# A change to a kernel

A Trainium2 kernel in Tile for eight cores. Each change is traced through the code before it is run; then its result is given, and at the end why.

## The inputs

From the reference program:

~~~python
kernel_name = 'mk_prb_d1_jaxref_r4_f7141c'
~~~

The reference program's inputs, by name, type and shape, before any split over the cores:

~~~text
L0_attn_input_tensor: bfloat16 [8, 512, 256]
L0_attn_ln_gamma: bfloat16 [256]
L0_attn_ln_beta: bfloat16 [256]
L0_attn_W_in: bfloat16 [256, 1160]
L0_attn_b_in: bfloat16 [1160]
L0_attn_A_log: bfloat16 [8]
L0_attn_D_skip: bfloat16 [8]
L0_attn_dt_bias: bfloat16 [8]
L0_attn_W_out: bfloat16 [512, 256]
L0_attn_b_out: bfloat16 [256]
L0_ffn_Wq: bfloat16 [256, 256]
L0_ffn_bq: bfloat16 [256]
L0_ffn_Wk: bfloat16 [256, 256]
L0_ffn_bk: bfloat16 [256]
L0_ffn_Wv: bfloat16 [256, 256]
L0_ffn_bv: bfloat16 [256]
L0_ffn_Wo: bfloat16 [256, 256]
L0_ffn_bo: bfloat16 [256]
L0_ffn_router_w: bfloat16 [256, 1]
L0_ffn_router_b: bfloat16 [1]
L0_ffn_W1: bfloat16 [4, 256, 1024]
L0_ffn_b1: bfloat16 [4, 1024]
L0_ffn_W2: bfloat16 [4, 1024, 256]
L0_ffn_b2: bfloat16 [4, 256]
L0_ffn_ln1_g: bfloat16 [256]
L0_ffn_ln1_b: bfloat16 [256]
L0_ffn_ln2_g: bfloat16 [256]
L0_ffn_ln2_b: bfloat16 [256]
~~~

## The kernel

This version passes the check below.

~~~python
from concourse import bass, mybir
from concourse.bass import MemoryType
from concourse.libnrt import PhysicalAddress, physical_to_logical_core_id
from concourse.replica_groups import get_dma_mask_from_physical
BF = mybir.dt.bfloat16
F32 = mybir.dt.float32
F16 = mybir.dt.float16
I32 = mybir.dt.int32
ACT = mybir.ActivationFunctionType
OP = mybir.AluOpType
AX = mybir.AxisListType
EPS = 1e-5
def input_shard_spec():
    return {"L0_attn_input_tensor": (("core_a", "core_b", "hbm"), None, None)}
def bc(ap, dim, n):
    s = list(ap.shape)
    return ap.unsqueeze(dim).broadcast_to(s[:dim] + [n] + s[dim:])
def to_rank0(arm):
    rank = arm.logical % 8
    chip = arm.pa.phys - arm.pa.phys % 8
    (dst,) = [c for c in range(chip, chip + 8) if physical_to_logical_core_id(c, arm.node_id_4) == arm.logical - rank]
    pa = PhysicalAddress.from_phys(dst, node_id=arm.node_id_4)
    return rank, pa, (0xFFFF if rank == 0 else get_dma_mask_from_physical(arm.pa.phys, dst))
def kernel(tc, ins, outs):
    nc = tc.nc
    V, S, T, G = nc.vector, nc.scalar, nc.tensor, nc.gpsimd
    A = {k[8:]: v for k, v in ins.items() if k.startswith("L0_attn_")}
    F = {k[7:]: v for k, v in ins.items() if k.startswith("L0_ffn_")}
    x_in = A["input_tensor"]
    pid = nc.partition_id(engines=[mybir.EngineType.SP, mybir.EngineType.Pool])
    import contextlib
    es = contextlib.ExitStack()
    with es:
        cst = es.enter_context(tc.tile_pool(name="cst", bufs=1))
        sm = es.enter_context(tc.tile_pool(name="sm", bufs=2))
        hp = es.enter_context(tc.tile_pool(name="hp", bufs=2))
        es_m = contextlib.ExitStack()
        es_a = contextlib.ExitStack()
        pha = es_a.enter_context(tc.tile_pool(name="pha", bufs=1))
        wk = es_a.enter_context(tc.tile_pool(name="wk", bufs=2))
        def ct(shape, dt, name):
            return cst.tile(shape, dt, name=name, tag=name)
        def at(shape, dt, name):
            return pha.tile(shape, dt, name=name, tag=name)
        one_bf = ct([128, 128], BF, "one_bf")
        V.memset(one_bf[:], 1.0)
        ident = ct([128, 128], BF, "ident")
        G.affine_select(out=ident[:], in_=one_bf[:], pattern=[[-1, 128]], compare_op=OP.is_equal, fill=0.0, base=0, channel_multiplier=1)
        hm = ct([128, 8], F32, "hm")
        V.memset(hm[:], 1.0)
        G.affine_select(out=hm[:], in_=hm[:], pattern=[[-16, 8]], compare_op=OP.is_ge, fill=0.0, base=0, channel_multiplier=1)
        G.affine_select(out=hm[:], in_=hm[:], pattern=[[16, 8]], compare_op=OP.is_ge, fill=0.0, base=15, channel_multiplier=-1)
        hmx = ct([128, 2], F32, "hmx")
        nhalf = ct([128, 8], F32, "nhalf")
        V.memset(nhalf[:], -0.5)
        epst = ct([128, 1], F32, "epst")
        V.memset(epst[:], EPS)
        eidx = ct([128, 4, 2], F32, "eidx")
        for e in range(4):
            G.memset(eidx[:, e, :], float(e))
        x_sb = ct([128, 4, 256], BF, "x_sb")
        def load_w(name, src, eng, kd, n):
            t = (at if name in ("win", "wq", "wkk", "wv", "wout") else ct)([128, kd, n], BF, name)
            eng.dma_start(out=t[:], in_=src.rearrange("(k p) n -> p k n", p=128))
            return t
        vr = ct([8, 128], BF, "vr")
        def row(r, src, n):
            nc.sync.dma_start(out=vr[r:r + n, :], in_=src.rearrange("(r c) -> r c", c=128))
        def bcast(name, src, n):
            t = ct([128, n], BF, name)
            nc.sync.dma_start(out=t[:], in_=bc(src, 0, 128))
            return t
        for tb in range(4):
            (nc.sync if tb % 2 == 0 else nc.scalar).dma_start(out=x_sb[:, tb, :], in_=x_in[0, tb * 128:(tb + 1) * 128, :])
        wq = load_w("wq", F["Wq"][:, :], nc.scalar, 2, 256)
        wkk = load_w("wkk", F["Wk"][:, :], nc.scalar, 2, 256)
        row(4, F["bq"][:], 2)
        row(6, F["bk"][:], 2)
        row(0, A["ln_gamma"][:], 2)
        row(2, A["ln_beta"][:], 2)
        win = at([128, 2, 1160], BF, "win")
        nc.sync.dma_start(out=win[:, :, 1024:1160], in_=A["W_in"][:, 1024:1160].rearrange("(k p) n -> p k n", p=128))
        vrb = ct([2, 128], BF, "vrb")
        nc.sync.dma_start(out=vrb[0:1, :], in_=A["b_in"][1024:1152].unsqueeze(0))
        nc.sync.dma_start(out=vrb[1:2, 0:64], in_=A["b_in"][1088:1152].unsqueeze(0))
        nc.sync.dma_start(out=vrb[1:2, 64:128], in_=A["b_in"][1024:1088].unsqueeze(0))
        dtb_b = bcast("dtb_b", A["dt_bias"][:], 8)
        binc_b = bcast("binc_b", A["b_in"][1024:1160], 136)
        alog_b = bcast("alog_b", A["A_log"][:], 8)
        vr2 = ct([32, 128], BF, "vr2")
        bv_b = bcast("bv_b", F["bv"][:], 256)
        wv = load_w("wv", F["Wv"][:, :], nc.sync, 2, 256)
        nc.sync.dma_start(out=win[:, :, 512:1024], in_=A["W_in"][:, 512:1024].rearrange("(k p) n -> p k n", p=128))
        dsk_b = bcast("dsk_b", A["D_skip"][:], 8)
        bin_b = bcast("bin_b", A["b_in"][512:1024], 512)
        brow = ct([128, 1024], BF, "brow")
        G.memset(brow[:], 0.0)
        nc.sync.dma_start(out=brow[0:1, 0:512], in_=A["b_in"][0:512].unsqueeze(0))
        nc.sync.dma_start(out=win[:, :, 0:512], in_=A["W_in"][:, 0:512].rearrange("(k p) n -> p k n", p=128))
        wo = load_w("wo", F["Wo"][:, :], nc.sync, 2, 256)
        wout = load_w("wout", A["W_out"][:, :], nc.sync, 4, 256)
        nc.sync.dma_start(out=brow[0:1, 512:768], in_=F["bo"][:].unsqueeze(0))
        nc.sync.dma_start(out=brow[0:1, 768:1024], in_=A["b_out"][:].unsqueeze(0))
        nc.sync.dma_start(out=brow[1:2, 768:1024], in_=F["ln2_b"][:].unsqueeze(0))
        g1_b = bcast("g1_b", F["ln1_g"][:], 256)
        b1l_b = bcast("b1l_b", F["ln1_b"][:], 256)
        g2_b = bcast("g2_b", F["ln2_g"][:], 256)
        rw_b = bcast("rw_b", F["router_w"].rearrange("a b -> (a b)"), 256)
        nc.sync.dma_start(out=vr2[:], in_=F["b1"].rearrange("e (r c) -> (e r) c", c=128))
        rb_b = bcast("rb_b", F["router_b"][:], 1)
        b2r = ct([128, 1024], BF, "b2r")
        G.memset(b2r[:], 0.0)
        b2d = ct([8, 2, 256], BF, "b2d")
        G.memset(b2d[:], 0.0)
        for q in range(2):
            nc.sync.dma_start(out=b2d[q * 4:q * 4 + 4, q, :], in_=F["b2"][:, :])
        nc.sync.dma_start(out=b2r[0:1, :], in_=F["b2"].rearrange("e n -> (e n)").unsqueeze(0))
        w1 = ct([128, 4, 2, 1024], BF, "w1")
        w2 = ct([128, 4, 8, 256], BF, "w2")
        for e in range(4):
            nc.sync.dma_start(out=w1[:, e], in_=F["W1"][e].rearrange("(k p) n -> p k n", p=128))
            nc.sync.dma_start(out=w2[:, e], in_=F["W2"][e].rearrange("(k p) n -> p k n", p=128))
        S.preload_act_table_set("natural_log_exp_and_others")
        one_h = ct([128, 128], F16, "one_h")
        G.memset(one_h[:], 1.0)
        row0 = ct([128, 128], BF, "row0")
        G.affine_select(out=row0[:], in_=one_bf[:], pattern=[[0, 128]], compare_op=OP.is_ge, fill=0.0, base=0, channel_multiplier=-1)
        row1 = ct([128, 128], BF, "row1")
        G.affine_select(out=row1[:], in_=one_bf[:], pattern=[[0, 128]], compare_op=OP.is_ge, fill=0.0, base=1, channel_multiplier=-1)
        tri_bf = ct([128, 128], BF, "tri_bf")
        G.affine_select(out=tri_bf[:], in_=one_bf[:], pattern=[[1, 128]], compare_op=OP.is_ge, fill=0.0, base=0, channel_multiplier=-1)
        tri_h = ct([128, 128], F16, "tri_h")
        G.affine_select(out=tri_h[:], in_=one_h[:], pattern=[[1, 128]], compare_op=OP.is_ge, fill=0.0, base=0, channel_multiplier=-1)
        u_h = ct([128, 128], F16, "u_h")
        G.affine_select(out=u_h[:], in_=one_h[:], pattern=[[-1, 128]], compare_op=OP.is_gt, fill=0.0, base=0, channel_multiplier=1)
        psA = es_a.enter_context(tc.tile_pool(name="psA", bufs=4, space=MemoryType.PSUM))
        psS = es_a.enter_context(tc.tile_pool(name="psS", bufs=2, space=MemoryType.PSUM))
        def pA(dt=F32, n=512):
            return psA.tile([128, n], dt, name="pA", tag="pA")
        def warm(n):
            wm = pA()
            for i in range(n):
                T.matmul(wm[:, 0:128], lhsT=one_bf[:], rhs=one_bf[:], start=True, stop=True)
        warm(44)
        man = {mybir.EngineType.PE, mybir.EngineType.Activation}
        es_m.enter_context(tc.manual_schedule(engines=man | {mybir.EngineType.DVE}))
        xst = ct([128, 4, 6], F32, "xst")
        mv = ct([128, 4, 2], F32, "mv")
        rs = ct([128, 2, 4], F32, "rs")
        ve = ct([128, 2, 4], F32, "ve")
        for i in range(2):
            b = slice(2 * i, 2 * i + 2)
            for tb in (2 * i, 2 * i + 1):
                V.bn_stats(out=xst[:, tb, :], in_=x_sb[:, tb, :])
            for tb in (2 * i, 2 * i + 1):
                V.bn_aggr(out=mv[:, tb, :], in_=xst[:, tb, :])
            V.tensor_scalar(out=ve[:, 0, b], in0=mv[:, b, 1], scalar1=EPS, scalar2=None, op0=OP.add)
            V.scalar_tensor_tensor(out=ve[:, 1, b], in0=ve[:, 0, b], scalar=EPS, in1=mv[:, b, 1], op0=OP.mult, op1=OP.add)
            S.activation(out=ve[:, :, b], in_=ve[:, :, b], func=ACT.Ln)
            S.activation(out=rs[:, :, b], in_=ve[:, :, b], func=ACT.Exp, scale=-0.5)
        xn = ct([128, 4, 256], F32, "xn")
        xnb = at([128, 4, 256], BF, "xnb")
        nmb = at([128, 4, 256], BF, "nmb")
        for i in range(4):
            V.tensor_scalar(out=xnb[:, i, :], in0=x_sb[:, i, :], scalar1=mv[:, i, 0:1], scalar2=rs[:, 0, i:i + 1], op0=OP.subtract, op1=OP.mult)
        def do_nmb(i):
            V.tensor_scalar(out=nmb[:, i, :], in0=x_sb[:, i, :], scalar1=mv[:, i, 0:1], scalar2=rs[:, 1, i:i + 1], op0=OP.subtract, op1=OP.mult)
        V.tensor_reduce(out=hmx[:], in_=hm[:].rearrange("p (i j) -> p j i", j=2), axis=AX.X, op=OP.add)
        do_nmb(0)
        xT = at([128, 2, 512], BF, "xT")
        uT = at([128, 2, 512], BF, "uT")
        pts = [pA(BF, 1024) for _ in range(2)]
        for tb in range(4):
            for kd in range(2):
                T.transpose(pts[kd][:, tb * 128:(tb + 1) * 128], xnb[:, tb, kd * 128:(kd + 1) * 128], ident[:])
        S.copy(out=xT[:, 0, :], in_=pts[0][:, 0:512])
        V.tensor_copy(out=xT[:, 1, :], in_=pts[1][:, 0:512])
        vc = ct([128, 10], F32, "vc")
        pt = pA(BF, 1024)
        T.transpose(pt[:, 0:8], vr[:], ident[0:8, 0:8])
        V.tensor_copy(out=vc[:, 0:8], in_=pt[:, 0:8])
        b1c = ct([128, 32], F32, "b1c")
        def do_b1c():
            pt = pA(BF, 1024)
            T.transpose(pt[:, 0:32], vr2[:], ident[0:32, 0:32])
            V.tensor_copy(out=b1c[:], in_=pt[:, 0:32])
        bq4 = ct([128, 2], F32, "bq4")
        V.tensor_scalar(out=bq4[:], in0=vc[:, 4:6], scalar1=0.25, scalar2=None, op0=OP.mult)
        qT = at([128, 2, 512], BF, "qT")
        kz = at([128, 2, 2, 512], BF, "kz")
        bkm = ct([128, 2, 2], F32, "bkm")
        for j in range(2):
            V.tensor_scalar(out=bkm[:, j, :], in0=vc[:, 6:8], scalar1=hmx[:, j:j + 1], scalar2=None, op0=OP.mult)
        vaug = at([128, 4, 16, 17], BF, "vaug")
        G.memset(vaug[:, :, :, 16:17], 1.0)
        def proj_fm(w, m):
            p = pA()
            for kd in range(2):
                T.matmul(p[:], lhsT=w[:, kd, m * 128:(m + 1) * 128], rhs=xT[:, kd, :], start=(kd == 0), stop=(kd == 1))
            return p
        def do_q(m):
            p = proj_fm(wq, m)
            if m == 0:
                for c in (slice(0, 256), slice(256, 512)):
                    S.activation(out=qT[:, m, c], in_=p[:, c], func=ACT.Identity, bias=bq4[:, m:m + 1], scale=0.25)
            else:
                V.tensor_scalar(out=qT[:, m, :], in0=p[:], scalar1=0.25, scalar2=bq4[:, m:m + 1], op0=OP.mult, op1=OP.add)
        def do_k(m):
            p = proj_fm(wkk, m)
            def mask(j, c=slice(0, 512)):
                V.tensor_scalar(out=kz[:, j, m, c], in0=p[:, c], scalar1=hmx[:, j:j + 1], scalar2=bkm[:, j, m:m + 1], op0=OP.mult, op1=OP.add)
            mask(0, slice(0, 256))
            mask(0, slice(256, 512))
            return lambda: mask(1)
        def do_v(kb):
            p = pA()
            for kd in range(2):
                T.matmul(p[:, 0:256], lhsT=xT[:, kd, kb * 128:(kb + 1) * 128], rhs=wv[:, kd, :], start=(kd == 0), stop=(kd == 1))
            src = p[:, 0:256].rearrange("p (h d) -> p h d", d=16)
            V.tensor_tensor(out=vaug[:, kb, :, 0:16], in0=src, in1=bv_b[:].rearrange("p (h d) -> p h d", d=16), op=OP.add)
        def do_uT():
            for kd in range(2):
                pt = pA(BF, 1024)
                for tb in range(4):
                    T.transpose(pt[:, tb * 128:(tb + 1) * 128], nmb[:, tb, kd * 128:(kd + 1) * 128], ident[:])
                V.tensor_scalar(out=uT[:, kd, :], in0=pt[:, 0:512], scalar1=vc[:, kd:kd + 1], scalar2=vc[:, 2 + kd:3 + kd], op0=OP.mult, op1=OP.add)
        for i in range(4):
            G.tensor_scalar(out=xn[:, i, :], in0=x_sb[:, i, :], scalar1=mv[:, i, 0:1], scalar2=rs[:, 0, i:i + 1], op0=OP.subtract, op1=OP.mult)
        btm = at([128, 4, 128], BF, "btm")
        G.memset(btm[:, :, 64:128], 0.0)
        dtp = ct([128, 4, 8], F32, "dtp")
        dbias = ct([128, 8], F32, "dbias")
        dI = at([128, 8, 128], BF, "dI")
        G.tensor_tensor(out=dI[:], in0=bc(ident[:], 1, 8), in1=bc(dsk_b[:], 2, 128), op=OP.mult)
        aneg = ct([128, 8], F32, "aneg")
        dab = ct([128, 32], F32, "dab")
        dtv = ct([128, 4, 8], F32, "dtv")
        dtf = dtp[:].rearrange("p a b -> p (a b)")
        dta = ct([128, 4, 8], F16, "dta")
        dtt = ct([128, 4, 8], F32, "dtt")
        dec = ct([128, 3, 4, 8], F32, "dec")
        def do_dt():
            S.activation(out=aneg[:], in_=alog_b[:], func=ACT.Exp)
            ps = []
            for tb in range(4):
                p = pA()
                for kd in range(2):
                    T.matmul(p[:, 0:136], lhsT=uT[:, kd, tb * 128:(tb + 1) * 128], rhs=win[:, kd, 1024:1160], start=(kd == 0), stop=(kd == 1))
                ps.append(p)
            for tb in range(4):
                V.tensor_tensor(out=dtp[:, tb, :], in0=ps[tb][:, 128:136], in1=dbias[:], op=OP.add)
            for tb in range(4):
                V.tensor_tensor(out=btm[:, tb, 0:64], in0=ps[tb][:, 0:64], in1=binc_b[:, 0:64], op=OP.add)
            V.scalar_tensor_tensor(out=dab[:], in0=dtf, scalar=-1.0, in1=dtf, op0=OP.mult, op1=OP.min)
            S.activation(out=dab[:], in_=dab[:], func=ACT.Exp)
            S.activation(out=dab[:], in_=dab[:], func=ACT.Ln, bias=1.0)
        def do_dt2():
            V.scalar_tensor_tensor(out=dtv[:].rearrange("p a b -> p (a b)"), in0=dtf, scalar=0.0, in1=dab[:], op0=OP.max, op1=OP.add)
            V.tensor_tensor(out=dtt[:], in0=dtv[:], in1=bc(aneg[:], 1, 4), op=OP.mult)
            V.tensor_scalar(out=dta[:], in0=dtt[:], scalar1=-1.0, scalar2=-60000.0, op0=OP.mult, op1=OP.max)
        def do_dec():
            pd = pA()
            dflat = dta[:].rearrange("p a b -> p (a b)")
            T.matmul(pd[:, 0:32], lhsT=tri_h[:], rhs=dflat, start=True, stop=True)
            T.matmul(pd[:, 32:64], lhsT=u_h[:], rhs=dflat, start=True, stop=True)
            T.matmul(pd[:, 64:96], lhsT=one_h[:], rhs=dflat, start=True, stop=True)
            S.preload_act_table_set("exp_and_others")
            S.activation(out=dec[:].rearrange("p a b c -> p (a b c)"), in_=pd[:, 0:96], func=ACT.Exp)
        attn = ct([128, 4, 256], BF, "attn")
        aT = ct([128, 2, 512], BF, "aT")
        x1 = ct([128, 4, 256], F32, "x1")
        x1T = ct([128, 2, 512], BF, "x1T")
        keys = ct([128, 4], F32, "keys")
        msk = ct([128, 4, 4], F32, "msk")
        l1 = ct([128, 4, 2], F32, "l1")
        rs1 = ct([128, 4], F32, "rs1")
        def ln1_t(half, ps):
            pt = ps(BF, 1024)
            for kd in range(2):
                for q in range(2):
                    c = (kd * 2 + q) * 128
                    T.transpose(pt[:, c:c + 128], attn[:, half * 2 + q, kd * 128:(kd + 1) * 128], ident[:])
            V.tensor_copy(out=aT[:, :, half * 256:(half + 1) * 256], in_=pt[:, 0:512].rearrange("p (k t) -> p k t", k=2))
        def ln1_w(tb, ps):
            p = ps()
            T.matmul(p[:, 0:256], lhsT=row0[:], rhs=brow[:, 512:768], start=True, stop=False)
            for kd in range(2):
                T.matmul(p[:, 0:256], lhsT=aT[:, kd, tb * 128:(tb + 1) * 128], rhs=wo[:, kd, :], start=False, stop=(kd == 1))
            V.tensor_tensor(out=x1[:, tb, :], in0=p[:, 0:256], in1=xn[:, tb, :], op=OP.add)
            st = sm.tile([128, 6], F32, name="st", tag="st")
            V.bn_stats(out=st[:], in_=x1[:, tb, :])
            V.bn_aggr(out=l1[:, tb, :], in_=st[:])
        def rstd(dst, mvs, on_act):
            v2 = sm.tile([128, 1], F32, name="v2", tag="v2")
            if on_act:
                S.activation(out=v2[:], in_=mvs, func=ACT.Ln, bias=epst[:, 0:1])
                S.activation(out=dst, in_=v2[:], func=ACT.Exp, scale=-0.5)
            else:
                V.tensor_scalar(out=v2[:], in0=mvs, scalar1=EPS, scalar2=None, op0=OP.add)
                G.tensor_tensor(out=dst, in0=v2[:], in1=nhalf[:, 0:1], op=OP.pow)
        def ln1_n(tb):
            V.scalar_tensor_tensor(out=x1[:, tb, :], in0=x1[:, tb, :], scalar=l1[:, tb, 0:1], in1=g1_b[:], op0=OP.subtract, op1=OP.mult)
            x1b = sm.tile([128, 256], BF, name="x1b", tag="x1b")
            V.scalar_tensor_tensor(out=x1b[:], in0=x1[:, tb, :], scalar=rs1[:, tb:tb + 1], in1=b1l_b[:], op0=OP.mult, op1=OP.add)
            G.tensor_scalar(out=x1[:, tb, :], in0=x1[:, tb, :], scalar1=rs1[:, tb:tb + 1], scalar2=None, op0=OP.mult)
            G.tensor_tensor(out=x1[:, tb, :], in0=x1[:, tb, :], in1=b1l_b[:], op=OP.add)
            return x1b
        def ln1_x(half, ps, x1bs, on_act):
            pt = ps(BF, 1024)
            for q in range(2):
                for kd in range(2):
                    c = (kd * 2 + q) * 128
                    T.transpose(pt[:, c:c + 128], x1bs[q][:, kd * 128:(kd + 1) * 128], ident[:])
            dst = x1T[:, :, half * 256:(half + 1) * 256]
            src = pt[:, 0:512].rearrange("p (k t) -> p k t", k=2)
            if on_act:
                S.copy(out=dst, in_=src)
            else:
                V.tensor_copy(out=dst, in_=src)
        def router(half):
            for tb in (half * 2, half * 2 + 1):
                kj = sm.tile([128, 256], F32, name="kj", tag="kj")
                V.scalar_tensor_tensor(out=kj[:], in0=x1[:, tb, :], scalar=1.0, in1=rw_b[:], op0=OP.mult, op1=OP.mult, accum_out=keys[:, tb:tb + 1])
            hs = slice(half * 2, half * 2 + 2)
            kk = sm.tile([128, 2], F32, name="kk", tag="kk")
            V.tensor_scalar(out=kk[:], in0=keys[:, hs], scalar1=rb_b[:, 0:1], scalar2=None, op0=OP.add)
            ki = sm.tile([128, 2], I32, name="ki", tag="ki")
            kf = sm.tile([128, 2], F32, name="kf", tag="kf")
            gt = sm.tile([128, 2], F32, name="gt", tag="gt")
            V.tensor_copy(out=ki[:], in_=kk[:])
            V.tensor_copy(out=kf[:], in_=ki[:])
            V.tensor_tensor(out=gt[:], in0=kf[:], in1=kk[:], op=OP.is_gt)
            V.tensor_tensor(out=ki[:], in0=kf[:], in1=gt[:], op=OP.subtract)
            V.tensor_scalar(out=ki[:], in0=ki[:], scalar1=3, scalar2=None, op0=OP.bitwise_and)
            V.tensor_copy(out=kf[:], in_=ki[:])
            V.tensor_tensor(out=msk[:, :, hs], in0=bc(kf[:], 1, 4), in1=eidx[:], op=OP.is_equal)
            mb = sm.tile([128, 2, 4], BF, name="mb", tag="mb")
            V.tensor_tensor(out=mb[:], in0=bc(kf[:], 2, 4), in1=eidx[:].rearrange("p e q -> p q e"), op=OP.is_equal)
            return mb
        def b2_t(mb, ps):
            pt = ps(BF, 1024)
            T.transpose(pt[0:8, 0:128], mb[:].rearrange("p q e -> p (q e)"), ident[:])
            mT = sm.tile([8, 128], BF, name="mT", tag="mT")
            V.tensor_copy(out=mT[:], in_=pt[0:8, 0:128])
            return mT
        def b2_x(half, mT, ps):
            p = ps()
            T.matmul(p[:], lhsT=mT[:], rhs=b2d[:].rearrange("p q n -> p (q n)"), start=True, stop=True)
            xv = x1[:, half * 2:half * 2 + 2, :].rearrange("p q n -> p (q n)")
            V.tensor_tensor(out=xv, in0=p[:], in1=xv, op=OP.add)
        act_q = []
        def flush(n=99):
            for _ in range(min(n, len(act_q))):
                act_q.pop(0)()
        wcb = at([128, 2, 128], BF, "wcb")
        G.tensor_copy(out=wcb[:, :, 0:64], in_=win[:, :, 1088:1152])
        G.tensor_copy(out=wcb[:, :, 64:128], in_=win[:, :, 1024:1088])
        bT = at([128, 512], BF, "bT")
        cT = at([128, 512], BF, "cT")
        G.memset(bT[64:128, :], 0.0)
        def do_vcb():
            pt = pA(BF, 1024)
            T.transpose(pt[:, 0:2], vrb[:], ident[0:2, 0:2])
            V.tensor_copy(out=vc[:, 8:10], in_=pt[:, 0:2])
        def do_bc():
            p = pA()
            for kd in range(2):
                T.matmul(p[:], lhsT=win[:, kd, 1024:1152], rhs=uT[:, kd, :], start=(kd == 0), stop=(kd == 1))
            V.tensor_scalar(out=bT[0:64, :], in0=p[0:64, :], scalar1=vc[0:64, 8:9], scalar2=None, op0=OP.add)
            p = pA()
            for kd in range(2):
                T.matmul(p[:], lhsT=wcb[:, kd, :], rhs=uT[:, kd, :], start=(kd == 0), stop=(kd == 1))
            V.tensor_scalar(out=cT[:], in0=p[:], scalar1=vc[:, 9:10], scalar2=None, op0=OP.add)
        xs = at([128, 4, 512], BF, "xs")
        sz = at([128, 4, 512], BF, "sz")
        dtx = at([128, 4, 512], BF, "dtx")
        dtxe = at([128, 4, 512], BF, "dtxe")
        ded = ct([128, 4, 8], F32, "ded")
        def hv(ap):
            return ap.rearrange("p (h d) -> p h d", d=64)
        def do_xs(tb):
            if tb == 0:
                V.tensor_tensor(out=ded[:], in0=dec[:, 1], in1=dtv[:], op=OP.mult)
            p = pA()
            for kd in range(2):
                T.matmul(p[:], lhsT=uT[:, kd, tb * 128:(tb + 1) * 128], rhs=win[:, kd, 512:1024], start=(kd == 0), stop=(kd == 1))
            V.tensor_tensor(out=xs[:, tb, :], in0=p[:], in1=bin_b[:], op=OP.add)
            G.tensor_tensor(out=hv(dtx[:, tb, :]), in0=hv(xs[:, tb, :]), in1=bc(dtv[:, tb, :], 2, 64), op=OP.mult)
            G.tensor_tensor(out=hv(dtxe[:, tb, :]), in0=hv(xs[:, tb, :]), in1=bc(ded[:, tb, :], 2, 64), op=OP.mult)
        def do_z(tb):
            p = pA()
            T.matmul(p[:], lhsT=row0[:], rhs=brow[:, 0:512], start=True, stop=False)
            for kd in range(2):
                T.matmul(p[:], lhsT=uT[:, kd, tb * 128:(tb + 1) * 128], rhs=win[:, kd, 0:512], start=False, stop=(kd == 1))
            def post():
                th = wk.tile([128, 512], BF, name="th", tag="th")
                S.activation(out=th[:], in_=p[:], func=ACT.Tanh, scale=0.5)
                V.scalar_tensor_tensor(out=sz[:, tb, :], in0=th[:], scalar=1.0, in1=p[:], op0=OP.add, op1=OP.mult)
            act_q.append(post)
        yT = at([128, 4, 512], BF, "yT")
        ss = {"bf": None, "f": None}
        drs = {}
        def do_dr(c):
            drs[c] = wk.tile([128, 8, 128], F16, name="dr", tag="dr")
            G.tensor_tensor(out=drs[c][:], in0=bc(tri_h[:], 1, 8), in1=bc(dta[:, c, :], 2, 128), op=OP.mult)
        gms = {}
        Ls = {}
        Ms = {}
        ys = {}
        def do_gm(c):
            cs = slice(c * 128, (c + 1) * 128)
            pg = pA()
            T.matmul(pg[:, 0:128], lhsT=bT[:, cs], rhs=cT[:, cs], start=True, stop=True)
            gms[c] = wk.tile([128, 128], BF, name="gm", tag="gm")
            V.tensor_tensor(out=gms[c][:], in0=pg[:, 0:128], in1=tri_bf[:], op=OP.mult)
        def do_L(c, hh):
            if hh == 0:
                Ls[c] = wk.tile([128, 8, 128], BF, name="L", tag="L")
                Ms[c] = wk.tile([128, 8, 128], BF, name="M", tag="M")
            L, M = Ls[c], Ms[c]
            pl = pA()
            T.matmul(pl[:], lhsT=u_h[:], rhs=drs[c][:, hh * 4:hh * 4 + 4, :].rearrange("p a b -> p (a b)"), start=True, stop=True)
            def post():
                S.activation(out=L[:, hh * 4:hh * 4 + 4, :].rearrange("p a b -> p (a b)"), in_=pl[:], func=ACT.Exp)
                V.tensor_tensor(out=M[:, hh * 4:hh * 4 + 4, :], in0=L[:, hh * 4:hh * 4 + 4, :], in1=bc(gms[c][:], 1, 4), op=OP.mult)
            act_q.append(post)
        yis = {}
        def do_yi(c):
            pi = pA()
            T.matmul(pi[:], lhsT=cT[:, c * 128:(c + 1) * 128], rhs=ss["bf"][:], start=True, stop=True)
            yis[c] = wk.tile([128, 512], BF, name="yi", tag="yi")
            V.tensor_tensor(out=hv(yis[c][:]), in0=hv(pi[:]), in1=bc(dec[:, 0, c, :], 2, 64), op=OP.mult)
        def do_y(c):
            py = pA()
            for h in range(8):
                hs = slice(h * 64, (h + 1) * 64)
                T.matmul(py[:, hs], lhsT=Ms[c][:, h, :], rhs=dtx[:, c, hs], start=True, stop=False)
                T.matmul(py[:, hs], lhsT=dI[:, h, :], rhs=xs[:, c, hs], start=False, stop=True)
            y = ys[c] = wk.tile([128, 512], BF, name="y", tag="y")
            if c == 0:
                V.tensor_tensor(out=y[:], in0=py[:], in1=sz[:, c, :], op=OP.mult)
            else:
                V.tensor_tensor(out=y[:], in0=py[:], in1=yis[c][:], op=OP.add)
                G.tensor_tensor(out=y[:], in0=y[:], in1=sz[:, c, :], op=OP.mult)
        def do_yT(c):
            pt = pA(BF, 1024)
            for j in range(4):
                T.transpose(pt[:, j * 128:(j + 1) * 128], ys[c][:, j * 128:(j + 1) * 128], ident[:])
            dst = yT[:, :, c * 128:(c + 1) * 128]
            src = pt[:, 0:512].rearrange("p (j t) -> p j t", j=4)
            if c < 2:
                V.tensor_scalar(out=dst, in0=src, scalar1=0.5, scalar2=None, op0=OP.mult)
            else:
                act_q.append(lambda: S.mul(out=dst, in_=src, mul=0.5))
        def do_state(c):
            ps = pA()
            T.matmul(ps[:], lhsT=btm[:, c, :], rhs=dtxe[:, c, :], start=True, stop=True)
            nf = wk.tile([128, 512], F32, name="st_f", tag="st_f")
            nb = wk.tile([128, 512], BF, name="st_bf", tag="st_bf")
            if ss["f"] is None:
                V.tensor_copy(out=nf[:], in_=ps[:])
            else:
                tmp = wk.tile([128, 512], F32, name="sttmp", tag="sttmp")
                G.tensor_tensor(out=hv(tmp[:]), in0=hv(ss["f"][:]), in1=bc(dec[:, 2, c, :], 2, 64), op=OP.mult)
                V.tensor_tensor(out=nf[:], in0=tmp[:], in1=ps[:], op=OP.add)
            G.tensor_copy(out=nb[:], in_=nf[:])
            ss["f"], ss["bf"] = nf, nb
        base = ct([128, 4, 256], F32, "base")
        xx = at([128, 4, 256], F32, "xx")
        def do_xx(i):
            G.tensor_tensor(out=xx[:, i, :], in0=x_sb[:, i, :], in1=xn[:, i, :], op=OP.add)
        def do_base(tb):
            p = pA()
            T.matmul(p[:, 0:256], lhsT=row1[:], rhs=brow[:, 768:1024], start=True, stop=False)
            for j in range(4):
                T.matmul(p[:, 0:256], lhsT=yT[:, j, tb * 128:(tb + 1) * 128], rhs=wout[:, j, :], start=False, stop=(j == 3))
            do_xx(tb)
            if tb == 0:
                V.tensor_tensor(out=base[:, tb, :], in0=p[:, 0:256], in1=xx[:, tb, :], op=OP.add)
                return
            def post():
                S.copy(out=base[:, tb, :], in_=p[:, 0:256])
                G.tensor_tensor(out=base[:, tb, :], in0=base[:, tb, :], in1=xx[:, tb, :], op=OP.add)
            act_q.append(post)
        o_sb = ct([128, 4, 2, 4, 2], F32, "o_rz")
        ptp = es_a.enter_context(tc.tile_pool(name="ptp", bufs=6))
        lim = ct([128, 2, 2], F32, "lim")
        bad = ct([128, 2], F32, "bad")
        badb = ct([128, 2], BF, "badb")
        bint = ct([1, 1], I32, "bint")
        def check_z(half):
            z = o_sb[:, half * 2:half * 2 + 2].rearrange("p a b c d -> p (a b c d)")
            V.tensor_reduce(out=lim[:, half, 0:1], in_=z, axis=AX.X, op=OP.max)
            V.tensor_reduce(out=lim[:, half, 1:2], in_=z, axis=AX.X, op=OP.min)
            V.tensor_scalar(out=bad[:, half:half + 1], in0=lim[:, half, 1:2], scalar1=1e-30, scalar2=None, op0=OP.is_lt)
            V.scalar_tensor_tensor(out=badb[:, half:half + 1], in0=lim[:, half, 0:1], scalar=1e20, in1=bad[:, half:half + 1], op0=OP.is_gt, op1=OP.add)
        def flag():
            pz = pA()
            for half in range(2):
                T.matmul(pz[0:1, 0:1], lhsT=one_bf[:, 0:1], rhs=badb[:, half:half + 1], start=(half == 0), stop=(half == 1))
            V.tensor_copy(out=bint[:], in_=pz[0:1, 0:1])
        def do_scores(half, m, j, kp):
            sc = [psS.tile([128, 2, 2, 256], F32, name="sc", tag="sc") for _ in range(2)]
            for k2 in range(2):
                kb = kp * 2 + k2
                for i in range(4):
                    r = slice(32 * i, 32 * i + 32)
                    T.matmul(sc[i // 2][:, i % 2, k2, :], lhsT=kz[r, j, m, kb * 128:(kb + 1) * 128], rhs=qT[r, m, half * 256:(half + 1) * 256], start=True, stop=True)
            pts = []
            for a in range(2):
                pt = ptp.tile([128, 2, 2, 256], BF, name="pt", tag="pt")
                S.activation(out=pt[:], in_=sc[a][:], func=ACT.Exp)
                pts.append(pt)
                if a == 0:
                    flush(1)
            flush()
            return pts
        def do_pv(half, m, j, pts):
            op = pA()
            o = op[:, 0:136].rearrange("p (q i c) -> p q i c", q=2, i=4)
            for i in range(4):
                for q in range(2):
                    for kb in range(4):
                        T.matmul(o[:, q, i, :], lhsT=pts[kb // 2][i // 2][:, i % 2, kb % 2, q * 128:(q + 1) * 128], rhs=vaug[:, kb, m * 8 + 2 * i + j, :], start=(kb == 0), stop=(kb == 3))
            qs = slice(half * 2, half * 2 + 2)
            rz = o_sb[:, qs, m, :, j]
            V.reciprocal(out=rz, in_=o[:, :, :, 16])
            V.tensor_tensor(out=attn[:, qs, m * 128:(m + 1) * 128].rearrange("p q (i j d) -> p q i j d", j=2, d=16)[:, :, :, j, :], in0=o[:, :, :, 0:16], in1=bc(rz, 3, 16), op=OP.mult)
            if m == 1 and j == 1 and half == 0:
                check_z(half)
        def relu(out, p, col, on_act):
            if on_act:
                S.activation(out=out, in_=p, func=ACT.Relu, bias=col)
            else:
                V.tensor_scalar(out=out, in0=p, scalar1=col, scalar2=0.0, op0=OP.add, op1=OP.max)
        def ffn0(e):
            box = {}
            def up(f2, late=False):
                if f2 == 0:
                    box["h"] = hp.tile([128, 8, 256], BF, name="hT", tag="hT")
                hT = box["h"]
                p = pA()
                for i in range(2):
                    f = f2 * 2 + i
                    for kd in range(2):
                        T.matmul(p[:, i * 256:(i + 1) * 256], lhsT=w1[:, e, kd, f * 128:(f + 1) * 128], rhs=x1T[:, kd, 0:256], start=(kd == 0), stop=(kd == 1))
                for i in range(2):
                    f = f2 * 2 + i
                    r = (hT[:, f, :], p[:, i * 256:(i + 1) * 256], b1c[:, e * 8 + f:e * 8 + f + 1])
                    relu(*r, late == "act")
            def down(q):
                hT = box["h"]
                p = pA()
                for f in range(8):
                    T.matmul(p[:, 0:256], lhsT=hT[:, f, q * 128:(q + 1) * 128], rhs=w2[:, e, f, :], start=(f == 0), stop=(f == 7))
                V.scalar_tensor_tensor(out=x1[:, q, :], in0=p[:, 0:256], scalar=msk[:, e, q:q + 1], in1=x1[:, q, :], op0=OP.mult, op1=OP.add)
            return [lambda late=False: up(0, late), lambda late=False: up(1, late), lambda late=False: up(2, late), lambda late=False: up(3, late), lambda: down(0), lambda: down(1)]
        def ln1(half, ps, on_act):
            box = {}
            def n(tb):
                box[tb] = ln1_n(tb)
            a, b = half * 2, half * 2 + 1
            w = [lambda tb=tb: (ln1_w(tb, ps), rstd(rs1[:, tb:tb + 1], l1[:, tb, 1:2], on_act)) for tb in (a, b)]
            return {
                "t": lambda: ln1_t(half, ps),
                "w": lambda: (w[0](), w[1]()),
                "n": lambda: (n(a), n(b)),
                "x": lambda: ln1_x(half, ps, (box[a], box[b]), on_act),
                "r": lambda: box.update(m=router(half)),
                "bt": lambda: box.update(m=b2_t(box["m"], ps)),
                "bx": lambda: b2_x(half, box["m"], ps),
            }
        def pF(dt=F32, n=1024):
            return psS.tile([128, 2 * n if dt == BF else 1024], dt, name="sc", tag="sc")
        def safe_softmax():
            rv = nc.values_load(bint[0:1, 0:1], min_val=0, max_val=256)
            kh = at([128, 2, 512], BF, "kh")
            qs = at([128, 2, 128], BF, "qs")
            vs = at([128, 4, 17], BF, "vs")
            mk2 = at([128, 2, 16], F32, "mk2")
            pf = at([128, 1024], BF, "pf")
            nm = at([128, 1], F32, "nm")
            rz = at([128, 1], F32, "rz")
            a_s = at([128, 256], BF, "a_s")
            aTs = at([128, 2, 128], BF, "aTs")
            x1s = at([128, 256], F32, "x1s")
            sts = at([128, 6], F32, "sts")
            l1s = at([128, 4], F32, "l1s")
            w1s = at([128, 2, 128], BF, "w1s")
            w2s = at([128, 256], BF, "w2s")
            hx = at([128, 256], BF, "hx")
            zz = at([128, 256], BF, "zz")
            with tc.If(rv > 0, preferred_fallthrough_block=False):
                G.memset(mk2[:], 0.0)
                G.memset(zz[:], 0.0)
                for m in range(2):
                    G.tensor_copy(out=mk2[:, m, m * 8:m * 8 + 8], in_=hm[:])
                with tc.For_i(0, 16, 1) as hd:
                    G.tensor_tensor(out=kh[:], in0=kz[:, 0], in1=kz[:, 1], op=OP.add)
                    for m in range(2):
                        G.tensor_scalar(out=kh[:, m, :], in0=kh[:, m, :], scalar1=mk2[:, m, bass.ds(hd, 1)], scalar2=None, op0=OP.mult)
                    G.tensor_copy(out=vs[:], in_=vaug[:, :, bass.ds(hd, 1), :].rearrange("p k a c -> p k (a c)"))
                    with tc.For_i(0, 4, 1) as qb:
                        G.tensor_copy(out=qs[:], in_=qT[:, :, bass.ds(qb * 128, 128)])
                        sc = pF()
                        for m in range(2):
                            T.matmul(sc[:, 0:512], lhsT=qs[:, m, :], rhs=kh[:, m, :], start=(m == 0), stop=(m == 1))
                        V.tensor_reduce(out=nm[:], in_=sc[:, 0:512], axis=AX.X, op=OP.max, negate=True)
                        S.activation(out=pf[:, 0:512], in_=sc[:, 0:512], func=ACT.Exp, bias=nm[:, 0:1])
                        tp = pF(BF)
                        for kb in range(4):
                            T.transpose(tp[:, kb * 128:(kb + 1) * 128], pf[:, kb * 128:(kb + 1) * 128], ident[:])
                        V.tensor_copy(out=pf[:, 512:1024], in_=tp[:, 0:512])
                        o = pF()
                        for kb in range(4):
                            T.matmul(o[:, 0:17], lhsT=pf[:, 512 + kb * 128:512 + (kb + 1) * 128], rhs=vs[:, kb, :], start=(kb == 0), stop=(kb == 3))
                        V.reciprocal(out=rz[:], in_=o[:, 16:17])
                        V.tensor_scalar(out=attn[:].rearrange("p q d -> p (q d)")[:, bass.ds(qb * 256 + hd * 16, 16)], in0=o[:, 0:16], scalar1=rz[:, 0:1], scalar2=None, op0=OP.mult)
                with tc.For_i(0, 4, 1) as tb:
                    G.tensor_copy(out=a_s[:], in_=attn[:, bass.ds(tb, 1), :].rearrange("p a d -> p (a d)"))
                    tp = pF(BF)
                    for kd in range(2):
                        T.transpose(tp[:, kd * 128:(kd + 1) * 128], a_s[:, kd * 128:(kd + 1) * 128], ident[:])
                    V.tensor_copy(out=aTs[:].rearrange("p k t -> p (k t)"), in_=tp[:, 0:256])
                    p = pF()
                    T.matmul(p[:, 0:256], lhsT=row0[:], rhs=brow[:, 512:768], start=True, stop=False)
                    for kd in range(2):
                        T.matmul(p[:, 0:256], lhsT=aTs[:, kd, :], rhs=wo[:, kd, :], start=False, stop=(kd == 1))
                    V.tensor_tensor(out=x1s[:], in0=p[:, 0:256], in1=xn[:, bass.ds(tb, 1), :].rearrange("p a d -> p (a d)"), op=OP.add)
                    V.bn_stats(out=sts[:], in_=x1s[:])
                    V.bn_aggr(out=l1s[:, 0:2], in_=sts[:])
                    V.tensor_scalar(out=l1s[:, 2:3], in0=l1s[:, 1:2], scalar1=EPS, scalar2=None, op0=OP.add)
                    G.tensor_tensor(out=l1s[:, 3:4], in0=l1s[:, 2:3], in1=nhalf[:, 0:1], op=OP.pow)
                    V.scalar_tensor_tensor(out=x1s[:], in0=x1s[:], scalar=l1s[:, 0:1], in1=g1_b[:], op0=OP.subtract, op1=OP.mult)
                    V.scalar_tensor_tensor(out=x1s[:], in0=x1s[:], scalar=l1s[:, 3:4], in1=b1l_b[:], op0=OP.mult, op1=OP.add)
                    G.tensor_copy(out=a_s[:], in_=x1s[:])
                    G.tensor_copy(out=x1[:, bass.ds(tb, 1), :].rearrange("p a d -> p (a d)"), in_=x1s[:])
                    tp = pF(BF)
                    for kd in range(2):
                        T.transpose(tp[:, kd * 128:(kd + 1) * 128], a_s[:, kd * 128:(kd + 1) * 128], ident[:])
                    V.tensor_copy(out=x1T[:, :, bass.ds(tb * 128, 128)], in_=tp[:, 0:256].rearrange("p (k t) -> p k t", k=2))
                router(0)
                with tc.For_i(0, 4, 1) as e:
                    acc = pF()
                    for q in range(2):
                        T.matmul(acc[:, q * 512:q * 512 + 256], lhsT=row0[:], rhs=b2r[:, bass.ds(e * 256, 256)], start=True, stop=False)
                    with tc.For_i(0, 8, 1) as f:
                        G.tensor_copy(out=w1s[:], in_=w1[:, bass.ds(e, 1), :, bass.ds(f * 128, 128)].rearrange("p a k n -> p (a k) n"))
                        G.tensor_copy(out=w2s[:], in_=w2[:].rearrange("p e f n -> p (e f n)")[:, bass.ds(e * 2048 + f * 256, 256)])
                        p = pF()
                        for kd in range(2):
                            T.matmul(p[:, 0:256], lhsT=w1s[:, kd, :], rhs=x1T[:, kd, 0:256], start=(kd == 0), stop=(kd == 1))
                        V.tensor_scalar(out=hx[:], in0=p[:, 0:256], scalar1=b1c[:, bass.ds(e * 8 + f, 1)], scalar2=0.0, op0=OP.add, op1=OP.max)
                        for q in range(2):
                            T.matmul(acc[:, q * 512:q * 512 + 256], lhsT=hx[:, q * 128:(q + 1) * 128], rhs=w2s[:], start=False, stop=False)
                    for q in range(2):
                        T.matmul(acc[:, q * 512:q * 512 + 256], lhsT=row0[:], rhs=zz[:], start=False, stop=True)
                        V.scalar_tensor_tensor(out=x1[:, q, :], in0=acc[:, q * 512:q * 512 + 256], scalar=msk[:].rearrange("p e t -> p (e t)")[:, bass.ds(e * 4 + q, 1)], in1=x1[:, q, :], op0=OP.mult, op1=OP.add)
        ff = [ffn0(e) for e in range(4)]
        def P(fn, *a):
            return lambda: fn(*a)
        def L2(c):
            return lambda: (do_L(c, 0), do_L(c, 1), do_dr(c + 1) if c < 3 else None)
        def xg(c):
            return lambda: (do_xs(c), do_gm(c))
        la = ln1(0, pA, False)
        plan = [
            [P(warm, 8), do_dt],
            [do_dt2, P(do_v, 0), P(do_v, 1), P(do_v, 2), P(do_v, 3), do_vcb, do_bc, do_dec, P(do_dr, 0), P(do_xs, 0)],
            [lambda: do_k(1)(), P(do_q, 1), P(do_gm, 0)],
            [L2(0), P(do_z, 0)],
            [xg(1)],
            [P(do_state, 0), P(do_y, 0), P(do_z, 1)],
            [L2(1), P(do_yT, 0)],
            [xg(2), P(do_yi, 1), P(do_base, 0)],
            [P(do_state, 1), P(do_y, 1), P(do_z, 2), la["t"]],
            [la["w"], L2(2), P(do_yT, 1)],
            [la["n"], xg(3), P(do_yi, 2), P(do_base, 1)],
            [P(do_state, 2), P(do_y, 2), L2(3), P(do_z, 3), do_b1c, la["x"]],
            [ff[0][0], ff[0][1], P(do_yT, 2), P(do_yi, 3)],
            [ff[0][2], ff[0][3], P(do_y, 3), la["r"], P(do_base, 2)],
            [ff[0][4], ff[1][0], P(do_yT, 3), la["bt"], ff[1][1]],
            [ff[0][5], P(do_base, 3), la["bx"], ff[1][2]],
        ]
        k1 = do_k(0)
        do_q(0)
        for i in range(1, 4):
            do_nmb(i)
        do_uT()
        V.tensor_tensor(out=dbias[:], in0=binc_b[:, 128:136], in1=dtb_b[:], op=OP.add)
        k1()
        es_m.close()
        es_m.enter_context(tc.manual_schedule(engines=man))
        steps = [(half, m, j, kp) for half in range(2) for m in range(2) for j in range(2) for kp in range(2)]
        prev = None
        cur = []
        for s, (half, m, j, kp) in enumerate(steps):
            flush(1)
            cur.append(do_scores(half, m, j, kp))
            if prev is not None:
                do_pv(*prev)
                prev = None
            if kp == 1:
                prev = (half, m, j, cur)
                cur = []
            for f in plan[s]:
                f()
        flush()
        S.preload_act_table_set("natural_log_exp_and_others")
        do_pv(*prev)
        lb = ln1(1, pA, True)
        def late(f, how="dve"):
            return lambda: f(how)
        for f in [late(ff[1][3], "act"), lb["t"], late(ff[2][0], "act"), lb["w"], P(check_z, 1), ff[1][4], lb["n"], late(ff[2][1], "act"), ff[1][5], flag, late(ff[2][2]), late(ff[2][3], "act"), late(ff[3][0]), lb["x"],
                  ff[2][4], late(ff[3][1], "act"), late(ff[3][2]), late(ff[3][3], "act"), ff[2][5], ff[3][4], ff[3][5]]:
            f()
        es_m.close()
        safe_softmax()
        es_a.close()
        psW = es.enter_context(tc.tile_pool(name="psW", bufs=3, space=MemoryType.PSUM))
        psB = es.enter_context(tc.tile_pool(name="psB", bufs=4, space=MemoryType.PSUM))
        def pB(dt=F32, n=512):
            return psB.tile([128, n], dt, name="pB", tag="pB")
        mine = ct([128, 4, 256], BF, "mine")
        l2 = ct([128, 4, 2], F32, "l2")
        rs2 = ct([128, 4], F32, "rs2")
        def ffn1(n, tb, e):
            ts = slice(tb * 128, tb * 128 + 128)
            box = []
            def up():
                hT = hp.tile([128, 8, 256], BF, name="hT", tag="hT")
                box.append(hT)
                for f4 in range(2):
                    p = pB()
                    for i in range(4):
                        f = f4 * 4 + i
                        for kd in range(2):
                            T.matmul(p[:, i * 128:(i + 1) * 128], lhsT=w1[:, e, kd, f * 128:(f + 1) * 128], rhs=x1T[:, kd, ts], start=(kd == 0), stop=(kd == 1))
                    for i in range(4):
                        f = f4 * 4 + i
                        relu(hT[:, f, 0:128], p[:, i * 128:(i + 1) * 128], b1c[:, e * 8 + f:e * 8 + f + 1], f4 == 0 or n in (0, 1, 6))
            def down_last():
                hT = box[0]
                st = sm.tile([128, 2, 6], F32, name="st2", tag="st2")
                for c in range(2):
                    cs = slice(c * 128, (c + 1) * 128)
                    p = pB()
                    for f in range(8):
                        T.matmul(p[:, 0:128], lhsT=hT[:, f, 0:128], rhs=w2[:, e, f, cs], start=(f == 0), stop=(f == 7))
                    V.scalar_tensor_tensor(out=x1[:, tb, cs], in0=p[:, 0:128], scalar=msk[:, e, tb:tb + 1], in1=x1[:, tb, cs], op0=OP.mult, op1=OP.add)
                    V.bn_stats(out=st[:, c, :], in_=x1[:, tb, cs])
                return st
            def down():
                hT = box[0]
                if n == 7:
                    return down_last()
                p = psW.tile([128, 256], F32, name="pW", tag="pW")
                for f in range(8):
                    T.matmul(p[:], lhsT=hT[:, f, 0:128], rhs=w2[:, e, f, :], start=(f == 0), stop=(f == 7))
                V.scalar_tensor_tensor(out=x1[:, tb, :], in0=p[:], scalar=msk[:, e, tb:tb + 1], in1=x1[:, tb, :], op0=OP.mult, op1=OP.add)
            return up, down
        every = ct([128, 4, 8, 256], BF, "every")
        cc = es.enter_context(tc.collective(replica_groups=[list(range(8))], shared_outs=[every[:]], sems=4))
        def ln2(tb, st=None):
            if st is None:
                st = sm.tile([128, 6], F32, name="st", tag="st")
                V.bn_stats(out=st[:], in_=x1[:, tb, :])
            V.bn_aggr(out=l2[:, tb, :], in_=st[:])
            rstd(rs2[:, tb:tb + 1], l2[:, tb, 1:2], True)
            V.scalar_tensor_tensor(out=x1[:, tb, :], in0=x1[:, tb, :], scalar=l2[:, tb, 0:1], in1=g2_b[:], op0=OP.subtract, op1=OP.mult)
            V.scalar_tensor_tensor(out=mine[:, tb, :], in0=x1[:, tb, :], scalar=rs2[:, tb:tb + 1], in1=base[:, tb, :], op0=OP.mult, op1=OP.add)
            for arm in tc.SwitchCoreId([mybir.EngineType.Pool]):
                rank, pa, mask = to_rank0(arm)
                cc.remote_dma(every[:, tb, rank, :], mine[:, tb, :], remote_sem=cc.sems[tb], pid=pa.pnc, routing_id=pa.rid, dma_engine_mask=mask)
            with tc.If(pid == 0):
                cc.wait_inc(cc.sems[tb], 96, acquire=[every[:, tb]])
                nc.sync.dma_start(out=outs[0][:, tb * 128:(tb + 1) * 128, :].rearrange("r p d -> p r d"), in_=every[:, tb])
        mb = router(1)
        units = [(tb, *ffn1(tb * 4 + e - 8, tb, e)) for tb in (2, 3) for e in range(4)]
        units[0][1]()
        for n, (tb, up, down) in enumerate(units):
            if n == 6:
                es_m.enter_context(tc.manual_schedule(engines=man | {mybir.EngineType.DVE}))
            if n + 1 < len(units):
                units[n + 1][1]()
            if n == 2:
                mT = b2_t(mb, pB)
            st = down()
            if n == 2:
                b2_x(1, mT, pB)
            if n in (1, 2):
                ln2(n - 1)
            if n == 3:
                ln2(2)
        es_m.close()
        ln2(3, st)
~~~

## The check

Each version is built for the chip and then run in the instruction-level simulator with its race detector on. The run must end, and the outputs must be finite and agree with the reference within bounds. A version can fail by a data race, a semaphore race, a deadlock, NaN or inf, wrong values, a read of memory that it has not written, or a refusal by the build. The simulator fills memory that was never written with NaN and refuses most reads of bytes that still belong to an earlier tile. Tile gives a tile its slot at its first write; tiles of one tag take their slots in the order in which the code first writes them, while other ready work may be reordered; a deadlock over slots is found when the kernel is built. The race detector takes semaphore waits and drains, with what follows from them, as order. Queue order serves between TensorE's matmuls and transposes, except in the row-tile case below; on another engine it does not order a compute instruction's write after an earlier compute instruction's read, whatever the distance. It also counts as data races, when nothing orders them, two engines on one PSUM bank and 32-partition quadrant, reads included; two matmuls from different row tiles of one tiling mode into one bank and quadrant; and two Pool instructions in which different Q7 cores both read or both write the same 16 partitions, the cores being counted from each operand's start partition. A wait on an engine's compute instruction covers its earlier compute instructions. Most reads of SBUF or PSUM bytes last written under another tensor's name are refused, padding included.

## Change 1, to the kernel above

~~~diff
--- before.py
+++ after.py
@@ -66,14 +66,16 @@
         vr = ct([8, 128], BF, "vr")
         def row(r, src, n):
             nc.sync.dma_start(out=vr[r:r + n, :], in_=src.rearrange("(r c) -> r c", c=128))
-        def bcast(name, src, n):
+        def bcast(name, src, n, eng=nc.sync):
             t = ct([128, n], BF, name)
-            nc.sync.dma_start(out=t[:], in_=bc(src, 0, 128))
+            eng.dma_start(out=t[:], in_=bc(src, 0, 128))
             return t
         for tb in range(4):
             (nc.sync if tb % 2 == 0 else nc.scalar).dma_start(out=x_sb[:, tb, :], in_=x_in[0, tb * 128:(tb + 1) * 128, :])
         wq = load_w("wq", F["Wq"][:, :], nc.scalar, 2, 256)
         wkk = load_w("wkk", F["Wk"][:, :], nc.scalar, 2, 256)
+        dtb_b = bcast("dtb_b", A["dt_bias"][:], 8, nc.scalar)
+        binc_b = bcast("binc_b", A["b_in"][1024:1160], 136, nc.scalar)
         row(4, F["bq"][:], 2)
         row(6, F["bk"][:], 2)
         row(0, A["ln_gamma"][:], 2)
@@ -84,8 +86,6 @@
         nc.sync.dma_start(out=vrb[0:1, :], in_=A["b_in"][1024:1152].unsqueeze(0))
         nc.sync.dma_start(out=vrb[1:2, 0:64], in_=A["b_in"][1088:1152].unsqueeze(0))
         nc.sync.dma_start(out=vrb[1:2, 64:128], in_=A["b_in"][1024:1088].unsqueeze(0))
-        dtb_b = bcast("dtb_b", A["dt_bias"][:], 8)
-        binc_b = bcast("binc_b", A["b_in"][1024:1160], 136)
         alog_b = bcast("alog_b", A["A_log"][:], 8)
         vr2 = ct([32, 128], BF, "vr2")
         bv_b = bcast("bv_b", F["bv"][:], 256)
@@ -240,6 +240,7 @@
         dtt = ct([128, 4, 8], F32, "dtt")
         dec = ct([128, 3, 4, 8], F32, "dec")
         def do_dt():
+            V.tensor_tensor(out=dbias[:], in0=binc_b[:, 128:136], in1=dtb_b[:], op=OP.add)
             S.activation(out=aneg[:], in_=alog_b[:], func=ACT.Exp)
             ps = []
             for tb in range(4):
@@ -249,9 +250,9 @@
                 ps.append(p)
             for tb in range(4):
                 V.tensor_tensor(out=dtp[:, tb, :], in0=ps[tb][:, 128:136], in1=dbias[:], op=OP.add)
+            V.scalar_tensor_tensor(out=dab[:], in0=dtf, scalar=-1.0, in1=dtf, op0=OP.mult, op1=OP.min)
             for tb in range(4):
                 V.tensor_tensor(out=btm[:, tb, 0:64], in0=ps[tb][:, 0:64], in1=binc_b[:, 0:64], op=OP.add)
-            V.scalar_tensor_tensor(out=dab[:], in0=dtf, scalar=-1.0, in1=dtf, op0=OP.mult, op1=OP.min)
             S.activation(out=dab[:], in_=dab[:], func=ACT.Exp)
             S.activation(out=dab[:], in_=dab[:], func=ACT.Ln, bias=1.0)
         def do_dt2():
@@ -686,15 +687,14 @@
         do_q(0)
         for i in range(1, 4):
             do_nmb(i)
-        do_uT()
-        V.tensor_tensor(out=dbias[:], in0=binc_b[:, 128:136], in1=dtb_b[:], op=OP.add)
-        k1()
-        es_m.close()
-        es_m.enter_context(tc.manual_schedule(engines=man))
+        plan[0] = [do_uT, P(warm, 8), do_dt, k1]
         steps = [(half, m, j, kp) for half in range(2) for m in range(2) for j in range(2) for kp in range(2)]
         prev = None
         cur = []
         for s, (half, m, j, kp) in enumerate(steps):
+            if s == 1:
+                es_m.close()
+                es_m.enter_context(tc.manual_schedule(engines=man))
             flush(1)
             cur.append(do_scores(half, m, j, kp))
             if prev is not None:
~~~

### Trace

**Step 1. Hunks.**
- `bcast` gains `eng=nc.sync`.
- `dtb_b` and `binc_b` load on the Activation queue right after `wkk`; their two sync loads go.
- In `do_dt`, the `dbias` add moves to the top, and `dab` moves in front of the four `btm` adds. Buffers: `dbias`, `dtp`, `dab`, `btm`, four `pA` tiles.
- `do_uT()`, the `dbias` add and `k1()` leave the prologue. `plan[0]` becomes `[do_uT, P(warm, 8), do_dt, k1]`. `pA` tiles and `uT`, `kz` are touched.
- The closing of the PE/Activation/DVE manual section moves to the start of `s == 1`.

**Step 2. The DMA hunk.** `eng.dma_start(out=t[:], in_=bc(src, 0, 128))` is a plain BF16 copy with no cast, so an HWDGE queue may issue it. The tiles keep their names, shapes and single-slot tags. Is any read placed ahead of the loads? The first reader of `binc_b` is the `dbias` add inside `do_dt`, traced far later, and Tile makes the wait. `bc` and `nc` are both bound when the default is evaluated. Nothing wrong here.

**Step 3. `dbias` and `dab`.** `dbias` is written at the head of `do_dt` and first read in `in1=dbias[:]` of the `dtp` adds, on the same engine, afterwards in code order. `do_dt` is called once, so the write is not repeated. `dab` reads `dtf`, all 32 columns of `dtp`; the loop writing `dtp[:, 0..3, :]` stands in front of it. It no longer waits for `btm`, whose values it never reads. On values this reordering is sound. It does leave the four `ps` tiles live a little longer: each tile has its last reader in the `btm` loop.

**Step 4. `uT`, `kz` and the first scores.** At `s = 0`, `do_scores(0, 0, 0, 0)` reads `kz[r, 0, 0, ...]` and `qT[r, 0, 0:256]`. `do_k(0)` runs `mask(0, slice(0, 256))` and `mask(0, slice(256, 512))` at once, and `do_q(0)` fills `qT[:, 0, :]`. Both still stand ahead of the loop. `s = 1` has the same `j = 0`. The first use of `j = 1` is `s = 2`, after `k1` in `plan[0]`. `uT` is first read in `do_dt`, after `do_uT`; `nmb[0..3]` are written by the earlier `do_nmb` calls. So no data arrives late in code order.

**Step 5. What `k1` holds.** `do_k` has `p = proj_fm(wkk, m)`, where `p = pA()`, and returns `lambda: mask(1)`, which reads `p[:, c]` over 512 columns. A tile's release depends on all of its accessors, so the K tile keeps its slot until that DVE instruction has run. The pool is `bufs=4`, and `pA` is its only tag. Each tile is one bank (512 fp32, or 1024 bf16, is 2 KiB). `psS` takes two tiles of 1024 fp32, two banks each; 4 + 4 = 8 banks, so four `pA` slots is all there is.

**Step 6. Order of first writes of `pA` in the new code.** Prologue: the first warm tile, `pts[0]`, `pts[1]`, the `vr` transpose, the K tile, the Q tile. Then `plan[0]`: two `pt` of `do_uT`, one warm tile, and `ps[0]` to `ps[3]`. `do_scores` in between uses `psS`, so it takes no `pA` slot.

Everything older than K, except the first warm tile, which has only TensorE writers, is released by readers preceding `k1`: the copies to `xT` and `vc`. The Q tile is released by the two Activation writes of `qT`. The `do_uT` tiles are released by the DVE writes of `uT`, which come ahead of `do_dt`. The warm tile has only TensorE writers. So on reaching `do_dt`, at best three slots are free and the fourth is K's.

**Step 7. `do_dt` by hand.** The PE writes `ps[0]`, `ps[1]`, `ps[2]` into the three free slots. Slots now: K, ps0, ps1, ps2. `ps[3]` needs a fifth.

DVE order in the code, from there:
1. `dbias`
2. `dtp[:, 0]`, `dtp[:, 1]`, `dtp[:, 2]`
3. `dtp[:, 3]`, reading `ps[3][:, 128:136]`
4. `dab`
5. `btm[:, 0]` to `btm[:, 3]`
6. `mask(1)` of `k1`

Which release can serve `ps[3]`? ps0 frees after `btm[:, 0]`; ps1 and ps2 after `btm[:, 1]` and `btm[:, 2]`; K after `mask(1)`. All four lie behind `dtp[:, 3]`, which waits for the matmul into `ps[3]`, which waits for a slot. That is a ring.

**Step 8. May DVE step around it?** Were DVE reorderable, `mask(1)` could go early: its inputs `p`, `hmx`, `bkm` have been ready for a long time. But the section in force was entered with `engines=man | {mybir.EngineType.DVE}`. The last hunk moves `es_m.close()` to `if s == 1:`, so all of `plan[0]` at `s = 0` is traced with DVE in code order. PE is in `man` too. If slots instead rotated strictly, the warm tile, the fourth `pA` after K, would already need K's slot; the `ps` tiles follow it on PE, and `k1` sits behind `do_dt`, so the ring closes there as well. The result does not hang on which free slot is picked.

**Step 9. Was the ring absent before?** `k1()` stood ahead of the loop, so K was released before `do_dt`. The four `ps` tiles then had four slots, with no other tile needing to outlive them. The count 4 fitted exactly, and the change adds a fifth live tile.

**Step 10. Remaining places.** `warm(8)` writes one tile with TensorE only. On Activation, the score Exps come before `aneg` and wait only on `sc` matmuls, which precede `do_uT` on PE; no second ring there. `do_dt2` at `s = 1` falls after the section switch and reads `dab` and `dtf` already traced. SBUF does not grow.

**Step 11. Weighing.** The DMA move and the reordered adds are harmless on data. Keeping the K tile across `do_dt` needs five live `pA` tiles in four slots, with DVE fixed in code order. This holds on every schedule and is met while slots are allocated, before any simulation. The forecast is a deadlock over `pA` slots, found at build.

Verdict before the run: it deadlocks (chance of passing: 4 in 100).

### Result

The version deadlocked.

~~~text
concourse.bass_interp.DeadlockException: Deadlock detected!
Tile pA_434 (needed by I-435, InstMatmult from kernel.py::249) is waiting for a slot of tag 'pA' (without tag= or offset=, a tile's tag is its name) of pool 'psA' (bufs=4); all of that tag's slots are held by pA_375, pA_425, pA_428, pA_431.
If the tiles on a line above must be live at the same time, raise bufs= for their tag or give some of them another tag.
Core 0, ins I-436, InstMatmult from kernel.py::249 deadlocked waiting for instruction I-435, InstMatmult from kernel.py::249 to start in instruction I-436
Core 0, ins I-440, InstTensorTensor from kernel.py::252 deadlocked waiting for instruction I-436, InstMatmult from kernel.py::249 to complete in instruction I-440
Core 0, ins I-441, InstTensorScalarPtr from kernel.py::253 deadlocked waiting for instruction I-440, InstTensorTensor from kernel.py::252 to complete in instruction I-441
Core 0, ins I-442, InstTensorTensor from kernel.py::255 deadlocked waiting for instruction I-441, InstTensorScalarPtr from kernel.py::253 to start in instruction I-442
Core 0, ins I-443, InstTensorTensor from kernel.py::255 deadlocked waiting for instruction I-442, InstTensorTensor from kernel.py::255 to start in instruction I-443
Core 0, ins I-444, InstTensorTensor from kernel.py::255 deadlocked waiting for instruction I-443, InstTensorTensor from kernel.py::255 to start in instruction I-444
Core 0, ins I-445, InstTensorTensor from kernel.py::255 deadlocked waiting for instruction I-436, InstMatmult from kernel.py::249 to complete in instruction I-445
Core 0, ins I-445, InstTensorTensor from kernel.py::255 deadlocked waiting for instruction I-440, InstTensorTensor from kernel.py::252 to start in instruction I-445
Core 0, ins I-446, InstActivation from kernel.py::256 deadlocked waiti
~~~

## Trying a fix

Steps 5 to 7 found this ring. `pA_434`, needed by I-435, is `ps[3]`; by step 7's count `pA_375` is the K tile and `pA_425`, `pA_428`, `pA_431` are `ps[0]` to `ps[2]`. A repair must place `k1` ahead of `do_dt`, keeping `dab` before `btm`.

~~~diff
--- before.py
+++ after.py
@@ -688,5 +688,5 @@
         for i in range(1, 4):
             do_nmb(i)
-        plan[0] = [do_uT, P(warm, 8), do_dt, k1]
+        plan[0] = [do_uT, P(warm, 8), k1, do_dt]
         steps = [(half, m, j, kp) for half in range(2) for m in range(2) for j in range(2) for kp in range(2)]
         prev = None
~~~

With `mask(1)` ahead of `dbias` on DVE, the K tile waits for nothing inside `do_dt`, so `ps[0]` to `ps[3]` fit the four slots exactly. The warm tile and the two `do_uT` tiles are also released without `do_dt`. Nothing is left spare, and a second fault could hide behind the build error, for example at the moved section boundary. From `s = 1` on, DVE may be reordered as before, so that risk looks small. Chance of passing: 90 in 100.

The patched version passed the check.

The run confirms that the build and check pass once K's last reader precedes `do_dt`; the patched version was not run on a chip. The patch cures the fault, giving up only the deferral of `mask(1)` behind `do_dt`. "A repair must place `k1` ahead of `do_dt`" is too strong: reading `ps[0]` into `btm[:, 0]` before the fourth `dtp` add would also free a slot. The DMA move was not tested alone.

## Why change 1 failed

Tile releases a tile only after all its accessors, and DVE keeps code order while its manual section is open. So a tile whose last reader stands behind `do_dt` counts against the four slots together with all four `ps` tiles. In the passing kernel `k1()` ran before the loop and freed K, and the four `ps` tiles fitted. The patched order restores that release while `do_uT` and `k1` stay in `plan[0]`.

On a chip. The build stops while the instructions are being ordered, so no program exists and nothing reaches a chip.

The trace in hindsight. Steps 5 to 7 decided it, and step 8 shut the way round it. Step 8's open alternative, strict rotation of slots, is settled by the message: the holders are an old tile and the three latest, so the warm tile did not stop at K's slot. The message gives no variable name; that the old holder is K follows from counting the printed code back from `ps[0]`. Step 9's account of the passing kernel agrees with its printed order, and the patched version passed with the four `ps` tiles unchanged.

To carry over. When the last reader of a tile is moved behind a block that allocates tiles of the same pool and tag, and the reading engine is held in code order, count the tiles live at each first write in the block, the one being written included, against `bufs`.
